# A change to a kernel

A Trainium2 kernel in raw Bass. Each change is traced through the code before it is run; then its result is given, and at the end why.

## The reference

~~~python
import numpy as np
import jax
import jax.numpy as jnp
def _softmax(x, axis=-1):
    return jax.nn.softmax(x, axis=axis)
def _gelu(x):
    return jax.nn.gelu(x, approximate=True)
def _silu(x):
    return jax.nn.silu(x)
def _sigmoid(x):
    return jax.nn.sigmoid(x)
def _layernorm(x, axis=-1, eps=1e-05):
    m = jnp.mean(x, axis=axis, keepdims=True)
    v = jnp.var(x, axis=axis, keepdims=True)
    return (x - m) / jnp.sqrt(v + eps)
def _scatter_add(tgt, idx, src, axis=0):
    return tgt.at[idx].add(src)
def _segment_sum(src, seg, n):
    return jax.ops.segment_sum(src, seg, n)
kernel_name = 'mk_rec_standalone_d1_rec_r8_d40e78'
def setup_inputs(seed: int=0):
    np.random.seed(seed)
    _w = jnp.asarray
    def _rec_inputs():
        import jax
        import jax.numpy as jnp
        _rk = jax.random.key(seed)
        r_inputs = -0.000612844 + 1.00049 * jax.random.normal(jax.random.fold_in(_rk, 1), (512, 50, 32), jnp.float32)
        return r_inputs
    r_inputs = _rec_inputs()
    def _L0_rec_setup():
        import jax, jax.numpy as jnp
        import numpy as np
        key = jax.random.key(seed)
        k1, k2 = jax.random.split(key)
        B, F, E = (256, 50, 32)
        inputs = jax.random.normal(k1, (B, F, E), dtype=jnp.float32)
        limit = np.sqrt(6.0 / (E + E)).astype(np.float32)
        bilinear_kernel = jax.random.uniform(k2, (F, E, E), dtype=jnp.float32, minval=-limit, maxval=limit)
        return {'inputs': inputs, 'bilinear_kernel': bilinear_kernel, 'field_size': F, 'embedding_size': E}
    _L0_rec_all = _L0_rec_setup()
    _L0_rec_in = {k: v for k, v in _L0_rec_all.items() if k in ('bilinear_kernel',)}
    del _L0_rec_all
    return {'r_inputs': r_inputs, 'L0_rec_bilinear_kernel': _L0_rec_in['bilinear_kernel']}
def reference(r_inputs, L0_rec_bilinear_kernel):
    import jax
    import jax.numpy as jnp
    def _L0_rec_ref(inputs, bilinear_kernel, field_size, embedding_size):
        import jax, jax.numpy as jnp
        import numpy as np
        x = jnp.reshape(inputs, (-1, field_size, embedding_size))
        proj = jnp.einsum('bfe,feg->bfg', x, bilinear_kernel)
        out = proj[:, :, None, :] * x[:, None, :, :]
        B = x.shape[0]
        return out.reshape(B, field_size * field_size, embedding_size)
    y = _L0_rec_ref(r_inputs, L0_rec_bilinear_kernel, 50, 32)
    return y
_drawn_inputs = setup_inputs
def setup_inputs(seed=0):
    import zlib
    import numpy as np
    out = dict(_drawn_inputs(seed))
    spreads = {}
    factors = {}
    for name, (base, spread) in spreads.items():
        noise = np.random.default_rng([zlib.crc32(name.encode()), seed]).standard_normal(out[name].shape)
        drawn = base * np.exp(spread * noise) if base else spread * noise
        out[name] = jnp.asarray(drawn.astype(out[name].dtype))
    for name, factor in factors.items():
        out[name] = (out[name] * factor).astype(out[name].dtype)
    return out
~~~

## The kernel

This version passes the check below.

~~~python
import concourse.bass as bass
from concourse import mybir
from contextlib import ExitStack
P = 128
RING = 27
LOTS = [1, 3] + [4] * 49
BANKS = 6
IN_FLIGHT = 8
CHUNKS = [1, 1, 1, 1, 2, 2, 2, 2, 2, 3, 3, 3, 4,
          4, 5, 5, 6, 7] + [9] * 16 + [2]
def spans(counts):
    at = 0
    for n in counts:
        yield at, at + n
        at += n
def field_products_kernel(nc: bass.Bass, x: bass.AP, w: bass.AP, out: bass.AP):
    fp32 = mybir.dt.float32
    ALU = mybir.AluOpType
    B, F, E = x.shape
    TILES = B // P
    ROW = F * E
    FIELDS = TILES * F
    HEAD = ROW // 2
    lots = list(spans(LOTS))
    chunks = list(spans(CHUNKS))
    assert TILES * P == B and lots[-1][1] == FIELDS and chunks[-1][1] == FIELDS
    assert all(a // RING == (b - 1) // RING for a, b in chunks)
    cuts = sorted({a for a, _ in lots} | {a for a, _ in chunks} | set(range(0, FIELDS, F)) | {FIELDS})
    pieces = list(zip(cuts, cuts[1:]))
    pieces_until = {b: k + 1 for k, (_, b) in enumerate(pieces)}
    lot_of = [n for n, (a, b) in enumerate(lots) for _ in range(a, b)]
    chunk_of = [c for c, (a, b) in enumerate(chunks) for _ in range(a, b)]
    def times_stored(c):
        return 16 * (c // IN_FLIGHT + 1)
    x_rows = x.rearrange("(p t) f e -> p (t f e)", p=P)
    w_rows = w.rearrange("f e g -> e f g")
    out_rows = out.rearrange("(p t) q e -> p (t q e)", p=P)
    with ExitStack() as ctx:
        def sb(name, shape):
            return ctx.enter_context(nc.sbuf_tensor(name, shape, fp32, align_bytes=256))
        def ps(name, shape):
            return ctx.enter_context(nc.psum_tensor(name, shape, fp32))
        def sem(name):
            return ctx.enter_context(nc.semaphore(name))
        ring = sb("ring", [P, RING * ROW])
        x_sb = sb("x_sb", [P, TILES * ROW])
        w_sb = sb("w_sb", [E, ROW])
        ident = sb("ident", [P, P])
        xT = sb("xT", [E, 2 * 4 * P])
        xT_ps = ps("xT_ps", [E, 2 * 512])
        proj_ps = ps("proj_ps", [P, BANKS * 512])
        x_head_loaded = sem("x_head_loaded")
        x_tile_loaded = sem("x_tile_loaded")
        x_loaded = sem("x_loaded")
        w_head_loaded = sem("w_head_loaded")
        w_loaded = sem("w_loaded")
        ident_zero = sem("ident_zero")
        ident_ready = sem("ident_ready")
        transposed = sem("transposed")
        xT_ready = sem("xT_ready")
        projected = sem("projected")
        filled = sem("filled")
        stored = [sem(f"stored{s}") for s in range(IN_FLIGHT)]
        w_fields = w_sb[:, :].rearrange("e (f g) -> e f g", g=E)
        with nc.Block() as block:
            @block.sync
            def _(sp):
                sp.dma_start(x_sb[:, 0:HEAD], x_rows[:, 0:HEAD]).then_inc(x_head_loaded, 16)
                sp.dma_start(x_sb[:, HEAD:ROW], x_rows[:, HEAD:ROW]).then_inc(x_tile_loaded, 16)
                sp.dma_start(w_fields[:, 4:F, :], w_rows[:, 4:F, :]).then_inc(w_loaded, 16)
                sp.dma_start(x_sb[:, ROW:TILES * ROW], x_rows[:, ROW:TILES * ROW]).then_inc(x_loaded, 16)
                for c, (a, b) in enumerate(chunks):
                    if c >= IN_FLIGHT:
                        sp.wait_ge(stored[c % IN_FLIGHT], times_stored(c - IN_FLIGHT))
                    sp.wait_ge(filled, pieces_until[b])
                    slot = a % RING
                    sp.dma_start(out_rows[:, a * ROW:b * ROW],
                                 ring[:, slot * ROW:(slot + b - a) * ROW]).then_inc(stored[c % IN_FLIGHT], 16)
                for c in range(len(chunks) - IN_FLIGHT, len(chunks)):
                    sp.wait_ge(stored[c % IN_FLIGHT], times_stored(c))
            @block.gpsimd
            def _(pool):
                nc.gpsimd.memset(ident[:, :], 0.0).then_inc(ident_zero, 1)
                pool.wait_ge(ident_zero, 1)
                nc.gpsimd.affine_select(out=ident[:, :], in_=ident[:, :], compare_op=ALU.not_equal, fill=1.0,
                                        base=0, pattern=[[-1, P]], channel_multiplier=1).then_inc(ident_ready, 1)
            @block.vector
            def _(dve):
                dve.wait_ge(x_head_loaded, 16)
                dve.wait_ge(x_tile_loaded, 16)
                freed = 0
                for a, b in pieces:
                    if a == F:
                        dve.wait_ge(x_loaded, 16)
                    while b > RING and freed <= chunk_of[b - 1 - RING]:
                        dve.wait_ge(stored[freed % IN_FLIGHT], times_stored(freed))
                        freed += 1
                    n = lot_of[a]
                    dve.wait_ge(projected, n + 1)
                    fields = b - a
                    slot = a % RING
                    x_col = (a // F) * ROW
                    proj_col = (n % BANKS) * 512 + (a - lots[n][0]) * E
                    nc.vector.tensor_tensor(
                        out=ring[:, slot * ROW:(slot + fields) * ROW].rearrange("p (i j e) -> p i j e", i=fields, e=E),
                        in0=x_sb[:, x_col:x_col + ROW].rearrange("p (a j e) -> p a j e", a=1, e=E)
                        .to_broadcast([P, fields, F, E]),
                        in1=proj_ps[:, proj_col:proj_col + fields * E].rearrange("p (i a g) -> p i a g", a=1, g=E)
                        .to_broadcast([P, fields, F, E]),
                        op=ALU.mult).then_inc(filled, 1)
            @block.scalar
            def _(act):
                act.dma_start(w_fields[:, 0:4, :], w_rows[:, 0:4, :]).then_inc(w_head_loaded, 16)
                for n, (a, b) in enumerate(lots):
                    half = (n % 2) * 512
                    width = (b - a) * P
                    act.wait_ge(transposed, n + 1)
                    if n >= 2:
                        act.wait_ge(projected, n - 1)
                    nc.scalar.copy(xT[:, half:half + width], xT_ps[:, half:half + width]).then_inc(xT_ready, 1)
            @block.tensor
            def _(pe):
                def transpose(n):
                    a, b = lots[n]
                    half = (n % 2) * 512
                    if n >= 2:
                        pe.wait_ge(xT_ready, n - 1)
                    if a <= F // 2 < b:
                        pe.wait_ge(x_tile_loaded, 16)
                    if a < F < b:
                        pe.wait_ge(x_loaded, 16)
                    for i in range(b - a):
                        last = nc.tensor.transpose(xT_ps[:, half + i * P:half + (i + 1) * P],
                                                   x_sb[:, (a + i) * E:(a + i + 1) * E], ident[:, :])
                    last.then_inc(transposed, 1)
                def project(n):
                    a, b = lots[n]
                    half = (n % 2) * 512
                    bank = (n % BANKS) * 512
                    pe.wait_ge(xT_ready, n + 1)
                    if n >= BANKS:
                        pe.wait_ge(filled, pieces_until[lots[n - BANKS][1]])
                    for i in range(b - a):
                        f = (a + i) % F
                        last = nc.tensor.matmul(proj_ps[:, bank + i * E:bank + (i + 1) * E],
                                                xT[:, half + i * P:half + (i + 1) * P],
                                                w_sb[:, f * E:(f + 1) * E], start=True, stop=True)
                    last.then_inc(projected, 1)
                pe.wait_ge(ident_ready, 1)
                pe.wait_ge(x_head_loaded, 16)
                transpose(0)
                pe.wait_ge(w_head_loaded, 16)
                for n in range(len(lots)):
                    if n + 1 < len(lots):
                        transpose(n + 1)
                    if n == 2:
                        pe.wait_ge(w_loaded, 16)
                    project(n)
_INS = ['r_inputs', 'L0_rec_bilinear_kernel']
def kernel(**inputs):
    import numpy as _np
    import concourse.bacc as _bacc
    from concourse import mybir as _mybir
    from concourse.bass_utils import run_bass_kernel_spmd as _run
    nc = _bacc.Bacc("TRN2", target_bir_lowering=False, num_devices=1)
    arrays, args = {}, []
    for name in _INS:
        a = _np.ascontiguousarray(inputs[name])
        arrays[f"in_{name}_dram"] = a
        args.append(nc.dram_tensor(f"in_{name}_dram", a.shape, _mybir.dt.from_np(a.dtype), kind="ExternalInput").ap())
    b, f, e = inputs['r_inputs'].shape
    out = nc.dram_tensor("out_0_dram", (b, f * f, e), _mybir.dt.float32, kind="ExternalOutput").ap()
    field_products_kernel(nc, *args, out)
    r = _run(nc, [arrays], core_ids=[0])
    return r.results[0]["out_0_dram"]
~~~

## The check

Each version is built for the chip and then run in the instruction-level simulator with its race detector on. The run must end, and the outputs must be finite and agree with the reference within bounds. A version can fail by a data race, a semaphore race, a deadlock, NaN or inf, wrong values, a read of memory that it has not written, or a refusal by the build. The simulator fills memory that was never written with NaN and refuses most reads of bytes that still belong to an earlier tile.

## Change 1, to the kernel above

~~~diff
--- before.py
+++ after.py
@@ -3,11 +3,11 @@
 from contextlib import ExitStack
 P = 128
 RING = 27
-LOTS = [1, 3] + [4] * 49
-BANKS = 6
+LOTS = [1, 2] + [3] * 8 + [1] + [4] * 43
+POOL = list(range(2, 27, 3))
+BANKS = 4
 IN_FLIGHT = 8
-CHUNKS = [1, 1, 1, 1, 2, 2, 2, 2, 2, 3, 3, 3, 4,
-          4, 5, 5, 6, 7] + [9] * 16 + [2]
+CHUNKS = [3, 4, 6, 7, 7] + [9] * 19 + [2]
 def spans(counts):
     at = 0
     for n in counts:
@@ -25,9 +25,11 @@
     chunks = list(spans(CHUNKS))
     assert TILES * P == B and lots[-1][1] == FIELDS and chunks[-1][1] == FIELDS
     assert all(a // RING == (b - 1) // RING for a, b in chunks)
-    cuts = sorted({a for a, _ in lots} | {a for a, _ in chunks} | set(range(0, FIELDS, F)) | {FIELDS})
-    pieces = list(zip(cuts, cuts[1:]))
-    pieces_until = {b: k + 1 for k, (_, b) in enumerate(pieces)}
+    cuts = sorted({a for a, _ in lots} | {a for a, _ in chunks} | set(range(0, FIELDS, F)) | set(range(RING))
+                  | {FIELDS})
+    pieces = [(a, b) for a, b in zip(cuts, cuts[1:]) if a not in POOL]
+    pieces_until = [sum(e <= b for _, e in pieces) for b in range(FIELDS + 1)]
+    pool_until = [sum(f < b for f in POOL) for b in range(FIELDS + 1)]
     lot_of = [n for n, (a, b) in enumerate(lots) for _ in range(a, b)]
     chunk_of = [c for c, (a, b) in enumerate(chunks) for _ in range(a, b)]
     def times_stored(c):
@@ -47,8 +49,10 @@
         w_sb = sb("w_sb", [E, ROW])
         ident = sb("ident", [P, P])
         xT = sb("xT", [E, 2 * 4 * P])
+        proj_sb = sb("proj_sb", [P, len(POOL) * E])
         xT_ps = ps("xT_ps", [E, 2 * 512])
         proj_ps = ps("proj_ps", [P, BANKS * 512])
+        pool_ps = ps("pool_ps", [P, 2 * 512])
         x_head_loaded = sem("x_head_loaded")
         x_tile_loaded = sem("x_tile_loaded")
         x_loaded = sem("x_loaded")
@@ -60,6 +64,8 @@
         xT_ready = sem("xT_ready")
         projected = sem("projected")
         filled = sem("filled")
+        proj_copied = sem("proj_copied")
+        pool_filled = sem("pool_filled")
         stored = [sem(f"stored{s}") for s in range(IN_FLIGHT)]
         w_fields = w_sb[:, :].rearrange("e (f g) -> e f g", g=E)
         with nc.Block() as block:
@@ -73,6 +79,8 @@
                     if c >= IN_FLIGHT:
                         sp.wait_ge(stored[c % IN_FLIGHT], times_stored(c - IN_FLIGHT))
                     sp.wait_ge(filled, pieces_until[b])
+                    if pool_until[b] > pool_until[a]:
+                        sp.wait_ge(pool_filled, pool_until[b])
                     slot = a % RING
                     sp.dma_start(out_rows[:, a * ROW:b * ROW],
                                  ring[:, slot * ROW:(slot + b - a) * ROW]).then_inc(stored[c % IN_FLIGHT], 16)
@@ -84,6 +92,16 @@
                 pool.wait_ge(ident_zero, 1)
                 nc.gpsimd.affine_select(out=ident[:, :], in_=ident[:, :], compare_op=ALU.not_equal, fill=1.0,
                                         base=0, pattern=[[-1, P]], channel_multiplier=1).then_inc(ident_ready, 1)
+                pool.wait_ge(x_head_loaded, 16)
+                pool.wait_ge(x_tile_loaded, 16)
+                for k, f in enumerate(POOL):
+                    pool.wait_ge(proj_copied, k + 1)
+                    nc.gpsimd.tensor_tensor(
+                        out=ring[:, f * ROW:(f + 1) * ROW].rearrange("p (j e) -> p j e", e=E),
+                        in0=x_sb[:, 0:ROW].rearrange("p (j e) -> p j e", e=E),
+                        in1=proj_sb[:, k * E:(k + 1) * E].rearrange("p (a g) -> p a g", a=1)
+                        .to_broadcast([P, F, E]),
+                        op=ALU.mult).then_inc(pool_filled, 1)
             @block.vector
             def _(dve):
                 dve.wait_ge(x_head_loaded, 16)
@@ -111,6 +129,13 @@
             @block.scalar
             def _(act):
                 act.dma_start(w_fields[:, 0:4, :], w_rows[:, 0:4, :]).then_inc(w_head_loaded, 16)
+                def copy_projection(n):
+                    f = lots[n][1] - 1
+                    if f in POOL:
+                        k = POOL.index(f)
+                        act.wait_ge(projected, n + 1)
+                        nc.scalar.copy(proj_sb[:, k * E:(k + 1) * E],
+                                       pool_ps[:, (k % 2) * 512:(k % 2) * 512 + E]).then_inc(proj_copied, 1)
                 for n, (a, b) in enumerate(lots):
                     half = (n % 2) * 512
                     width = (b - a) * P
@@ -118,6 +143,8 @@
                     if n >= 2:
                         act.wait_ge(projected, n - 1)
                     nc.scalar.copy(xT[:, half:half + width], xT_ps[:, half:half + width]).then_inc(xT_ready, 1)
+                    if n >= 1:
+                        copy_projection(n - 1)
             @block.tensor
             def _(pe):
                 def transpose(n):
@@ -142,8 +169,13 @@
                         pe.wait_ge(filled, pieces_until[lots[n - BANKS][1]])
                     for i in range(b - a):
                         f = (a + i) % F
-                        last = nc.tensor.matmul(proj_ps[:, bank + i * E:bank + (i + 1) * E],
-                                                xT[:, half + i * P:half + (i + 1) * P],
+                        to = proj_ps[:, bank + i * E:bank + (i + 1) * E]
+                        if a + i in POOL:
+                            k = POOL.index(a + i)
+                            if k >= 2:
+                                pe.wait_ge(proj_copied, k - 1)
+                            to = pool_ps[:, (k % 2) * 512:(k % 2) * 512 + E]
+                        last = nc.tensor.matmul(to, xT[:, half + i * P:half + (i + 1) * P],
                                                 w_sb[:, f * E:(f + 1) * E], start=True, stop=True)
                     last.then_inc(projected, 1)
                 pe.wait_ge(ident_ready, 1)
~~~

### Trace

1. Hunks in order.
 - Constants: LOTS, new POOL, BANKS 6 to 4, CHUNKS.
 - `cuts` gains every field below RING; `pieces` drops POOL fields; `pieces_until` becomes a list; new `pool_until`.
 - New SBUF `proj_sb`, new PSUM `pool_ps`; semaphores `proj_copied`, `pool_filled`.
 - The sync queue gains a `pool_filled` wait; GpSimd gains nine multiplies into `ring`.
 - Scalar gains `copy_projection`, called one lot late.
 - `project` sends POOL fields to `pool_ps`, behind a `proj_copied` wait.

2. Sizes of the lists. B = 512, so TILES = 4 and FIELDS = 200. LOTS: 1 + 2 + 24 + 1 + 172 = 200. CHUNKS: 3+4+6+7+7 = 27, plus 171 = 198, plus 2 = 200, in 25 chunks. Every multiple of 27 up to 189 is a chunk edge, and the last chunk (198, 200) lies in 189..215, so both asserts hold and no piece wraps the ring. POOL = 2, 5, ..., 26, nine fields. Lot 0 is (0,1), lot 1 (1,3), lots 2 to 9 are (3,6) to (24,27), lot 10 (27,28), then (28,32), and so on.

3. Does each POOL field sit last in its lot? Lot n for n = 1..9 ends at 3n, so its last field is 3n-1 = POOL[n-1]. Thus k = n-1 in both `copy_projection` and `project`. Lots 0 and 10 end in fields 0 and 27, outside POOL, and all later fields exceed 26. The vector columns `(a - lots[n][0]) * E` therefore still name columns 0 and 1, which PE writes. The indices agree.

4. Space. PSUM: `xT_ps` 4 KiB is two banks, `proj_ps` four, `pool_ps` two: eight, exactly full. SBUF per partition: ring 27*6400 = 172800; x_sb 25600; w_sb 6400; ident 512; xT 4096; proj_sb 9*32*4 = 1152, padded 1280. Total 210688 bytes against about 208 KiB by the Trainium skill (SBUF). The fit leaves about 2,100 bytes.

5. Are the early loads still covered by waits? `w_head_loaded` gives fields 0..3; lots 0 and 1 use 0..2; `if n == 2: pe.wait_ge(w_loaded, 16)` precedes lot 2, fields 3..5. HEAD = 800 columns is fields 0..24; lot 9 = (24,27) satisfies `a <= F // 2 < b`, so PE waits `x_tile_loaded`. Edges 28, 32, ..., 48, 52 give lot (48,52) with 48 < 50 < 52, so `x_loaded` is waited for. The vector piece starting at 50 exists because 50 is a cut.

6. `proj_ps` with four banks. Lot 4 waits `filled >= pieces_until[1]` = 1; lot 5 waits `pieces_until[3]` = 2, the pieces (0,1) and (1,2). Lot 8 waits for end 12: 8 pieces. Lot 13, reusing lot 9's bank, waits for end 27: 18 pieces, which includes 24 and 25. The vector engine increments once per piece in `pieces` order, so each count names the right reads. The last lot, 53, waits for lot 49's end, an edge of `cuts`. Banks are not rewritten under a reader.

7. Is `pool_ps` free of a PE/Scalar conflict? Bank k%2. Write k = 0 comes with lot 1; Scalar waits `projected >= 2` before its copy. Write k = 2 (lot 3) waits `proj_copied >= 1`; k = 8 (lot 9) waits 7, meaning k = 6 has been copied. The wait stands before that matmul, which is the lot's last and carries the `projected` increment. The Trainium skill (TensorE) states that matmuls complete in program order, so earlier fields of the lot are covered too. No two engines meet in the bank.

8. Could Scalar's extra wait lock PE? Iteration 2 of Scalar copies xT of lot 2, raising `xT_ready` to 3, then waits `projected >= 2`. PE has by then project(1) needing only `xT_ready >= 2`, already given. PE's project(3) needs `xT_ready >= 4`, from iteration 3, which follows iteration 2's copy, so `proj_copied >= 1` is on its way without PE. Last trip: iteration 10 needs `transposed >= 11`, from transpose(10), issued ahead of project(9); project(9) needs `xT_ready >= 10` and `proj_copied >= 7`, both from iterations 9 and 8, plus `filled` for lot 5, whose pieces end below 27 and need no store. Then `projected >= 10` releases copy k = 8. There is no cycle.

9. The GpSimd multiplies. Operands are `ring`, `x_sb` and `proj_sb`, all SBUF, so the ban on PSUM is respected. `x_sb[:, 0:ROW]` follows waits on both halves of tile 0. `proj_sb` slot k is written by Scalar before `proj_copied` reaches k+1, and each k has its own slot, never rewritten. Output is [P, 50, 32] fp32 and in1 is broadcast over j, the same product as the vector one. Field f < 27 equals its slot and belongs to tile 0, so column 0 is right. Consecutive instructions touch disjoint output, so the warning about unsynchronized Q7 cores does not bite here.

10. Stores. Chunk 0 = (0,3): `filled >= 2`, `pool_filled >= 1`. Chunk 1 = (3,7): `filled >= 5` (fields 0,1,3,4,6), `pool_filled >= 2`. Chunk 2: 4. Chunk 3: 6. Chunk 4 = (20,27): 18 and 9. Later chunks hold no POOL field and, of `filled` and `pool_filled`, wait on `filled` alone. All bytes have a writer that is awaited.

11. Ring reuse: can the vector engine overwrite a GpSimd slot too early? Piece (27,28) has chunk_of[0] = 0, so `stored[0] >= 16`. That store was issued only after `pool_filled >= 1`, so slot 2, rewritten later, is ordered after both the GpSimd write and the DMA read. Mid-trip: piece (40,44) reaches chunk_of[16] = 3 and waits `stored[3]`. Final piece: chunk_of[172] is the chunk (171,180), index 21, and `stored[5] >= 48`. Each semaphore has one store in flight, because chunk c waits for c-8 before issue, so partial counts cannot mix.

12. Can the slower GpSimd path stall everything? The vector engine at field 27 waits chunk 0, which waits GpSimd's k = 0, which waits Scalar's copy, which waits lot 1. Field 36+ waits chunk 2 or later, again only first-ring work. PE's lookahead stops at four lots, but nothing in the first 27 fields depends on a lot beyond 10, so the chain drains.

13. Weighing: the riskiest new access is PE rewriting `pool_ps` while Scalar may read it; `pe.wait_ge(proj_copied, k - 1)` closes it. GpSimd's ring writes are closed by `pool_filled` before the store. SBUF space is close but summed under the limit. The forecast is that the version passes.

Verdict before the run: it passes the check (chance of passing: 91 in 100).

### Result

The version passed the check. It also gave the right result on a Trainium2 chip.

## Why change 1 passed

A near version failed with a data race:

~~~text
PsumBankConflict: PSUM bank conflict (core 0): Activation READ(proj_ps) and the earlier DVE READ(proj_ps) both use PSUM bank 3, partitions 0-31, and nothing orders them: the earlier instruction is DVE instruction #2 and engine Activation is only synchronized with DVE instructions through #0.
Prior Instruction I-170 : DVE TensorTensor wait:S[projected]>=2 out=[dt.float32@ring_set+1600:[[43200, 128], [1, 1600]]] in=[dt.float32@x_sb_set:[[6400, 128], [1, 1600]], dt.float32@proj_ps_set+512:[[3072, 128], [32, 1], [0, 50], [1, 32]]] op=AluOpType.mult  update:S[filled]++1
[cut]
~~~

From that version to this one (the hunks that bear on the fault; one other is left out):

~~~diff
--- before.py
+++ after.py
@@ -53,4 +53,5 @@
         xT_ps = ps("xT_ps", [E, 2 * 512])
         proj_ps = ps("proj_ps", [P, BANKS * 512])
+        pool_ps = ps("pool_ps", [P, 2 * 512])
         x_head_loaded = sem("x_head_loaded")
         x_tile_loaded = sem("x_tile_loaded")
@@ -130,11 +131,10 @@
                 act.dma_start(w_fields[:, 0:4, :], w_rows[:, 0:4, :]).then_inc(w_head_loaded, 16)
                 def copy_projection(n):
-                    a, b = lots[n]
-                    if b - 1 in POOL:
-                        k = POOL.index(b - 1)
-                        col = (n % BANKS) * 512 + (b - 1 - a) * E
+                    f = lots[n][1] - 1
+                    if f in POOL:
+                        k = POOL.index(f)
                         act.wait_ge(projected, n + 1)
                         nc.scalar.copy(proj_sb[:, k * E:(k + 1) * E],
-                                       proj_ps[:, col:col + E]).then_inc(proj_copied, 1)
+                                       pool_ps[:, (k % 2) * 512:(k % 2) * 512 + E]).then_inc(proj_copied, 1)
                 for n, (a, b) in enumerate(lots):
                     half = (n % 2) * 512
@@ -168,10 +168,13 @@
                     if n >= BANKS:
                         pe.wait_ge(filled, pieces_until[lots[n - BANKS][1]])
-                        if lots[n - BANKS][1] - 1 in POOL:
-                            pe.wait_ge(proj_copied, pool_until[lots[n - BANKS][1]])
                     for i in range(b - a):
                         f = (a + i) % F
-                        last = nc.tensor.matmul(proj_ps[:, bank + i * E:bank + (i + 1) * E],
-                                                xT[:, half + i * P:half + (i + 1) * P],
+                        to = proj_ps[:, bank + i * E:bank + (i + 1) * E]
+                        if a + i in POOL:
+                            k = POOL.index(a + i)
+                            if k >= 2:
+                                pe.wait_ge(proj_copied, k - 1)
+                            to = pool_ps[:, (k % 2) * 512:(k % 2) * 512 + E]
+                        last = nc.tensor.matmul(to, xT[:, half + i * P:half + (i + 1) * P],
                                                 w_sb[:, f * E:(f + 1) * E], start=True, stop=True)
                     last.then_inc(projected, 1)
~~~

The easiest place to break was the projection that Scalar copies out for GpSimd while Vector reads the other projections of the same lot.

In the near version both came from `proj_ps`. The message names a Vector read at `proj_ps_set+512`, writing `ring_set+1600`: field 1 of lot 1. The Scalar read's address is cut. It is likely `copy_projection(1)` for field 2, at column 512 + 1*32 = 544, in the same bank. Both engines wait for `projected` to reach 2, so that semaphore releases both and orders neither. The columns are disjoint, but the deciding rule, from the message and the Trainium skill (PSUM), goes by bank and 32-partition quadrant, and two reads count.

Here `to = pool_ps[...]` sends the nine POOL fields to banks of their own and Scalar copies from there. Vector never reads `pool_ps`, since `if a not in POOL` drops those pieces, and Scalar never reads `proj_ps`. Only PE and Scalar share a `pool_ps` bank. They are ordered by `act.wait_ge(projected, n + 1)` before the read and by `pe.wait_ge(proj_copied, k - 1)` before the rewrite two POOL fields later. `BANKS = 4` makes room: 2 + 4 + 2 = 8 banks.

The trace in hindsight. The forecast was right. Steps 3 and 7 decided it: POOL fields end their lots with k = n - 1, and the `pool_ps` banks are touched by PE and Scalar only, under waits. No step that decides the run is false. Step 12 says too much in one clause: it calls the wait of every field from 36 on first-ring work, but from the piece (54, 56) on Vector waits for chunk 5 and later, which hold second-ring fields; none of those is a POOL field, so its conclusion stands. Step 7 asked only about PE against Scalar. The Scalar read against a Vector read in one bank, which broke the near version, was covered by its closing "No two engines meet in the bank" without being posed as a question. The pass settles the SBUF fit of step 4 and the wait chains of steps 8 and 12. No step rested on left-out lines.

To carry over. When a change gives a second engine a share of a matmul's results, check whether both engines read the same PSUM bank and quadrant: disjoint columns and a shared producer wait do not order two readers.
